# A change to a kernel

A Trainium2 kernel in raw Bass. Each change is traced through the code before it is run; then its result is given, and at the end why.

## The inputs

From the reference program:

~~~python
kernel_name = 'mk_decoder_preln_d2_seqx_r4_78df49'
~~~

The reference program's inputs, by name, type and shape:

~~~text
x: float32 [8, 256, 512]
ctx_2048: float32 [8, 256, 512]
mask_BxS2_ik0: int32 [8, 256]
L0_attn_w_qkv: float32 [1536, 512]
L0_attn_w_out: float32 [512, 512]
L0_attn_w_c1: float32 [128, 512]
L0_attn_w_c2: float32 [1, 128]
L0_xattn_Wq: float32 [512, 512]
L0_xattn_bq: float32 [512]
L0_xattn_Wk: float32 [512, 512]
L0_xattn_bk: float32 [512]
L0_xattn_Wv: float32 [512, 512]
L0_xattn_bv: float32 [512]
L0_xattn_Wo: float32 [512, 512]
L0_xattn_bo: float32 [512]
L0_xattn_ln_gamma: float32 [512]
L0_xattn_ln_beta: float32 [512]
L0_xattn_residual_scale: float32 []
L0_ffn_gate_weight: float32 [64, 512]
L0_ffn_Wg: float32 [64, 352, 512]
L0_ffn_Wu: float32 [64, 352, 512]
L0_ffn_Wd: float32 [64, 512, 352]
L0_ffn_Sg: float32 [704, 512]
L0_ffn_Su: float32 [704, 512]
L0_ffn_Sd: float32 [512, 704]
L1_attn_in_proj_w: float32 [1284, 512]
L1_attn_conv_w: float32 [768, 4]
L1_attn_conv_b: float32 [768]
L1_attn_dt_bias: float32 [4]
L1_attn_A_log: float32 [4]
L1_attn_D: float32 [4]
L1_attn_norm_w: float32 [512]
L1_attn_out_proj_w: float32 [512, 512]
L1_xattn_gamma: float32 []
L1_ffn_Wr: float32 [512, 8]
L1_ffn_br: float32 [8]
L1_ffn_W1: float32 [512, 2048]
L1_ffn_b1: float32 [2048]
L1_ffn_W2: float32 [2048, 512]
L1_ffn_b2: float32 [512]
L1_ffn_A1: float32 [8, 16, 512]
L1_ffn_B1: float32 [8, 2048, 16]
L1_ffn_A2: float32 [8, 16, 2048]
L1_ffn_B2: float32 [8, 512, 16]
~~~

## The kernel

This version passes the check below. Parts that the changes do not touch are left out, as marked.

~~~python
from contextlib import ExitStack
import numpy as np
import concourse.bass as bass
from concourse import mybir
ALU = mybir.AluOpType
ACT = mybir.ActivationFunctionType
AX = mybir.AxisListType
F32 = mybir.dt.float32
U32 = mybir.dt.uint32
I32 = mybir.dt.int32
F32R = mybir.dt.float32r
BF16 = mybir.dt.bfloat16
P = 128
NSEQ, S, D = 8, 256, 512
T = NSEQ * S
NT = S // P
KC = D // P
EPS = 1e-5
HEADS = 16
HD = D // HEADS
HPC = P // HD
WINDOW = 64
QK_SCALE = float(np.float32(HD ** -0.5))
SCORE_CLIP = 50.0
ROOT_HD = float(np.float32(HD ** 0.5))
NEG = -1e30
HALF = P // 2
LPAIRS = HEADS // 2
SUM_ONE = float(np.float32(1.0) + np.float32(1e-8))
E, M, TOPK = 64, 352, 6
NG, TG = 8, 3
EPG = E // NG
CAP = 192
MS = 704
MS_CHUNKS = [(m, min(P, MS - m)) for m in range(0, MS, P)]
M_CHUNKS = [(m, min(P, M - m)) for m in range(0, M, P)]
C_TILES = [(0, P), (P, CAP - P)]
SMALL = CAP - P
PRODUCTS = ((0, 0), (0, 1), (1, 0))
DROPPED = 1 << 15
TURN_SEMS = """
stats_ready rstd_ready normed_ready rowsT_psum colsT_ready dve_link pool_link attn_ready out_psum
resid_ready
""".split()
TURN_SEMS_1 = """
beta_added qk_proj qk_raw_ready rope_cos_ready rope_ready v_psum v_ready scores_psum lmin_ready
# ... lines 47 to 53 stand in the diff
act_sh_ready ahi_ready alo_ready down_psum shared_ready left_ready place_ready route_ready sel_ready pos_psum slot_ready route_init
hr_in0 hr_in1 xr_in0 xr_in1 so_out0 so_out1 rt_out0 rt_out1
""".split()
TURN_SEMS_3 = """
h_hi_ready h_lo_ready cx_hi_ready cx_lo_ready srec_ready recT_psum rec_ready
xbc_psum xbc_raw_ready conv_ready convtanh_ready xbc_ready z_psum ztanh_ready zs_ready dt_psum
# ... lines 60 to 66 stand in the diff
        self.nc, self.ctx, self.by_name, self.counts = nc, ctx, {}, {}
        shared = max(TURN_SEMS_1, TURN_SEMS_2, TURN_SEMS_3, key=len)
        for name in TURN_SEMS + shared:
            self[name]
        for names in (TURN_SEMS_1, TURN_SEMS_2, TURN_SEMS_3):
            for name, of in zip(names, shared):
                self.by_name[name] = self.by_name[of]
        nums = [self.by_name[n].num for n in TURN_SEMS + shared]
        assert nums == list(range(nums[0], nums[0] + len(nums)))
        self.turn_range = range(nums[0], nums[0] + len(nums))
    def __getitem__(self, name):
        if name not in self.by_name:
            self.by_name[name] = self.ctx.enter_context(self.nc.semaphore(name))
        return self.by_name[name]
    def link(self, eng, name, ins):
        self.counts[name] = self.counts.get(name, 0) + 1
        ins.then_inc(self[name], 1)
        eng.wait_ge(self[name], self.counts[name])
    def end_turn(self, eng, i, base, chain=None):
        if chain is not None:
            self.counts[chain] = 0
        eng.drain().then_inc(self["turn_done"], 1)
        eng.wait_ge(self["turn_go"], i + (base + 1))
    def clear_turn(self, sp, i, base):
        self.alone(sp)
        sp.wait_ge(self["turn_done"], (i + (base + 1)) * 4)
        self.alone(sp)
        sp.sem_clear(self.turn_range)
        sp.sem_inc(self["turn_go"], 1)
        sp.wait_ge(self["turn_go"], i + (base + 1))
        self.alone(sp)
    def alone(self, eng):
        eng.sem_inc(self["passed"], 1)
def layernorm_stats(dve, sy, src, st, mv, before=None):
    for j in range(NT):
        if before is not None:
            before(j)
        sy.link(dve, "dve_link", dve.bn_stats(st[:, j, :], src[:, j, :]))
        dve.bn_aggr(mv[:, j, :], st[:, j, :]).then_inc(sy["stats_ready"], 1)
def layernorm_apply(dve, sy, k, src, dst, mv, rstd):
    for j in range(NT):
        dve.wait_ge(sy["rstd_ready"], NT * k + j + 1)
        dve.tensor_scalar(dst[:, j, :], src[:, j, :], mv[:, j, 0:1], rstd[:, j:j + 1],
                          ALU.subtract, ALU.mult).then_inc(sy["normed_ready"], 1)
def layernorm_rows(dve, sy, k, src, dst, st, mv, rstd, before=None):
    layernorm_stats(dve, sy, src, st, mv, before)
    layernorm_apply(dve, sy, k, src, dst, mv, rstd)
def rstd_pool(pool, sy, k, mv, ve, rstd, minus_half):
    for j in range(NT):
        pool.wait_ge(sy["stats_ready"], NT * k + j + 1)
        sy.link(pool, "pool_link", pool.tensor_scalar(ve[:, j:j + 1], mv[:, j, 1:2], EPS, None, ALU.add))
        pool.tensor_tensor(rstd[:, j:j + 1], ve[:, j:j + 1], minus_half[:, 0:1], ALU.pow
                           ).then_inc(sy["rstd_ready"], 1)
def transposes_pe(pe, ident, src, bank, j):
    for kc in range(KC):
        ins = pe.transpose(bank[:, kc * P:(kc + 1) * P], src[:, j, kc * P:(kc + 1) * P], ident)
    return ins
# ... lines 124 to 127 left out
PER_SEQ = {"qk_proj": 2 * KC, "qk_raw_ready": 2 * KC, "rope_cos_ready": KC,
# ... lines 129 to 134 left out
def due(name, i, k):
    return i * PER_SEQ[name] + k
# ... lines 137 to 193 left out
def load_slots(sp, sy, dr, idx, e, b):
    slot_token = dr["slot_token"]
    sp.dma_start(idx[:, 0:1], slot_token[bass.ds(e * CAP, P)]).then_inc(sy[f"idx_in{b}"], 16)
    sp.dma_start(idx[0:CAP - P, 1:2], slot_token[bass.ds(e * CAP + P, CAP - P)]).then_inc(sy[f"idx_in{b}"], 16)
def gather_expert(pool, sy, dr, xg, idx, b):
    rows = dr["normed_rows"].rearrange("n s d -> (n s) d")
    for t, (c0, w) in enumerate(C_TILES):
        pool.indirect_dma_start(
            out=xg[0:w, t, :], out_offset=None, in_=rows,
            in_offset=bass.IndirectOffsetOnAxis(ap=idx[0:w, t:t + 1], axis=0)).then_inc(sy[f"xg_in{b}"], 16)
def turned_rows(bank, t):
    return bank(t)[:, :].rearrange("p (c t) -> p c t", c=2)[:, :, 0:CAP]
def turn_expert(pe, sy, ident, bank, xg):
    for kc in range(KC):
        for t in range(2):
            at = (kc % 2) * 2 * P + t * P
            ins = pe.transpose(bank(kc // 2)[:, at:at + P], xg[:, t, kc * P:(kc + 1) * P], ident)
    ins.then_inc(sy["exT_psum"], 1)
def turned_hi(act, sy, bank, xT2):
    for t in range(2):
        ins = act.activation(xT2[0][:, 2 * t:2 * t + 2, :], turned_rows(bank, t), ACT.Copy)
    ins.then_inc(sy["exT_hi"], 1)
def turned_lo(dve, sy, bank, xT2):
    for t in range(2):
        ins = dve.tensor_tensor(xT2[1][:, 2 * t:2 * t + 2, :], turned_rows(bank, t),
                                xT2[0][:, 2 * t:2 * t + 2, :].bitcast(F32), ALU.subtract)
    ins.then_inc(sy["exT_lo"], 1)
def expert_gate_up(pe, sy, bank, wgu2, xT2, e, m):
    m0, w = M_CHUNKS[m]
    for gu in range(2):
        for i, (wp, xp) in enumerate(PRODUCTS):
            if m == 0 and i == 0:
                pe.wait_ge(sy["wgu_hi"], e * 2 + (gu + 1))
            if m == 0 and wp:
                pe.wait_ge(sy["wgu_lo"], e * 2 + (gu + 1))
            for kc in range(KC):
                ins = pe.matmul(bank(2 + m)[0:w, gu * CAP:(gu + 1) * CAP],
                                wgu2[wp][:, gu, kc, m0:m0 + w], xT2[xp][:, kc, :],
                                start=(i == 0 and kc == 0), stop=(i == 2 and kc == KC - 1))
    ins.then_inc(sy["egu_psum"], 1)
def phase1(nc, sy, const, dr, held, nseq=NSEQ):
    with ExitStack() as ctx:
        def sb(name, shape, dt=F32):
            return ctx.enter_context(nc.sbuf_tensor(name, shape, dt))
        w_slot, w_out = held["w_slot"], held["w_out"]
        w_x = {"k": held["w_xk"], "v": held["w_xv"], "o": sb("w_xo", [P, KC, D])}
        cosT, sinT = sb("cosT", [P, S]), sb("sinT", [P, S])
        wmask_b, ident_b = sb("wmask_b", [P, S], BF16), sb("ident_b", [P, P], BF16)
        bq, bk = sb("bq", [P, KC]), sb("bk", [P, KC])
        rows_bc, gamma = sb("rows_bc", [P, 3, D]), held["gamma"]
        rs, rs_bo = sb("rs", [P, 1]), sb("rs_bo", [P, D])
        mask_i = sb("mask_i", [P, NT], I32)
        hi = sb("hi", [P, NT])
        h, x = held["so"]
        xn = held["xn"]
        hn, ctxT = held["hn"], held["ctxT"]
        hT2 = [sb(f"hT_{part}", [P, KC, S], F32R) for part in ("hi", "lo")]
# ... lines 251 to 263 stand in the diff
        one_hot, spread = sb("one_hot", [P, KC, HD]), sb("spread", [P, KC, P])
        rec, recb = sb("rec", [P, 2, S]), sb("recb", [P, 2, S])
        cosq2 = [cosq, rec]
        xrec = recb[:, 0, :]
        st, mv, ve, rstd = (held["norm"][n] for n in ("st", "mv", "ve", "rstd"))
        ident, bank, bank_pair = const["ident"], const["bank"], const["bank_pair"]
        last = nseq - 1
        Q, K, V, XQ = range(4)
        flat = {n: held[n][:].rearrange("p a b -> p (a b)") for n in ("w_sg", "w_su", "w_sd")}
        NP = KC * D
        def raw_piece(u, n):
            if u < XQ:
                return flat[("w_sg", "w_su", "w_sd")[u]][:, n * D:(n + 1) * D]
            return (flat["w_sg"][:, NP:NP + D], flat["w_su"][:, NP:NP + D], flat["w_sd"][:, NP:NP + D],
                    flat["w_sd"][:, NP + D:NP + 2 * D])[n]
        def split_done(u, n):
            return KC * u + n + 1
        def stored(u):
            return 16 * (u // 2 + 1)
        def loaded(u, i):
            if u in (Q, V):
                return 32 + 80 * (i - 1) + (16 if u == Q else 80)
            return 32 + 32 * (i - 1) + (16 if u == K else 32)
        def norm_in(i):
            return 0 if i == 0 else 4 * i - 2
        def norm_attn(i):
            return 4 * i + 1
        def norm_delta(i):
            return 4 * i + (3 if i < last else 2)
        def norm_out(i):
            return norm_delta(i) + 1
        def normed_in(i):
            return 0 if i == 0 else NT * (3 * i - 1)
        def normed_attn(i):
            return NT * (3 * i + 1)
        def normed_out(i):
            return NT * (3 * i + (3 if i < last else 2))
        def turned_in(i):
            return NT * 2 * i
        def turned_attn(i):
            return NT * (2 * i + 1)
        def key_bank(i, c):
            return bank(7 if i >= 1 and c < 3 else 2 + c % 2)
        def turned_bank(at, j):
            return bank(2 + j if at and at % (2 * NT) == 0 else j)
        gu2, h32, cols2 = held["gu2"], held["h32"], held["hT2"][0]
        turned_all, split_all = NT * 2 * nseq, 4 * KC
        hr_bank, SHARED_LO = bank(7), (1, 2, 4, 6)
        n_early, n_late = 5, KC + 10
        block = ctx.enter_context(nc.Block())
        @block.sync
        def _(sp):
            def load_x(i):
                sp.dma_start(xn[:], dr["x"][i]).then_inc(sy["x_in"], 16)
            def load_ctx(i):
                sp.dma_start(ctxT[:], dr["ctxT"][i]).then_inc(sy["ctx_in"], 16)
                sp.dma_start(mask_i[:], dr["mask"][i]).then_inc(sy["mask_in"], 16)
            def store(i):
# ... lines 322 to 324 left out
            def shift_values(i):
                sp.wait_ge(sy["v_ready"], due("v_ready", i, NT))
                sp.dma_start(v_mid[0:HALF, :], v[HALF:P, 0, :]).then_inc(sy["vs_in"], 16)
                sp.dma_start(v_mid[HALF:P, :], v[0:HALF, 1, :]).then_inc(sy["vs_in"], 16)
# ... lines 329 to 332 left out
            def store_unit(u):
                sp.wait_ge(sy["w_lo"], split_done(u, KC - 1))
# ... lines 335 to 339 left out
            load_raw(Q, 0, KC, "wq_in")
            for dst, src in ((cosT, "cosT"), (sinT, "sinT")):
# ... lines 342 to 344 left out
            sp.dma_start(wmask, dr["wmask"]).then_inc(sy["w1_in"], 16)
# ... lines 346 to 352 left out
            for dst, rows in ((rows_bc[:, 0:2, :], slice(0, 2)), (gamma[:].unsqueeze(1), slice(2, 3)),
# ... lines 354 to 356 left out
            for i in range(nseq):
# ... lines 358 to 370 left out
                if i < last:
                    sp.wait_ge(sy["v_psum"], due("v_psum", i, NT))
                    if i == 0:
                        sp.wait_ge(sy["slot_a"], stored(V))
# ... lines 375 to 381 left out
                    if i == 0:
                        sp.wait_ge(sy["slot_b"], stored(XQ))
# ... lines 384 to 403 left out
        def _(pool):
            rstd_pool(pool, sy, norm_in(0), mv, ve, rstd, const["minus_half"])
            sy.link(pool, "pool_link", pool.memset(one_hot[:], 0.0))
            pool.memset(one_hot[:, 0, KC:HD], SUM_ONE)
# ... lines 408 to 410 left out
            pool.affine_select(out=spread[:].rearrange("p c (r d) -> p c r d", r=HPC),
                               in_=spread[:].rearrange("p c (r d) -> p c r d", r=HPC),
                               compare_op=ALU.not_equal, fill=1.0, base=0,
                               pattern=[[-1, KC], [-HD, HPC], [0, HD]], channel_multiplier=1
                               ).then_inc(sy["init1"], 1)
            pool.wait_ge(sy["w1_in"], n_early * 16)
            for i in range(nseq):
                if i >= 1:
                    rstd_pool(pool, sy, norm_delta(i - 1), mv, ve, rstd, const["minus_half"])
                for n in range(KC):
                    pool.wait_ge(sy["qk_raw_ready"], due("qk_raw_ready", i, 2 * n + 2))
                    if n >= 2:
                        pool.wait_ge(sy["rope_ready"], due("rope_ready", i, n - 1))
                    pool.tensor_tensor(cosq2[n % 2][:], qk_raw[:, 2 * n:2 * n + 2, :],
                                       cosT[:].unsqueeze(1).broadcast_to([P, 2, S]), ALU.mult
                                       ).then_inc(sy["rope_cos_ready"], 1)
                    if n == 1 and i >= 1:
                        rstd_pool(pool, sy, norm_out(i - 1), mv, ve, rstd, const["minus_half"])
                pool.wait_ge(sy["mask_in"], (i + 1) * 16)
                sy.link(pool, "pool_link", pool.tensor_copy(hi[:], mask_i[:]))
                sy.link(pool, "pool_link", pool.tensor_scalar(hi[:], hi[:], 0.5, None, ALU.is_gt))
                pool.tensor_scalar(hi[:], hi[:], 2 * SCORE_CLIP * ROOT_HD, -SCORE_CLIP * ROOT_HD,
                                   ALU.mult, ALU.add).then_inc(sy["clip_bounds"], 1)
                rstd_pool(pool, sy, norm_attn(i), mv, ve, rstd, const["minus_half"])
                if i == 0:
                    pool.wait_ge(sy["w1b_in"], n_late * 16)
                    pool.wait_ge(sy["rs_ready"], 1)
                    pool.tensor_scalar(rs_bo[:], rows_bc[:, 1, :], rs[:, 0:1], None, ALU.mult)
                if i < last:
                    rstd_pool(pool, sy, norm_in(i + 1), mv, ve, rstd, const["minus_half"])
                pool.wait_ge(sy["normed_ready"], normed_attn(i) + NT)
                for j in range(NT):
                    ins = pool.tensor_tensor(x[:, j, :], x[:, j, :], rows_bc[:, 2, :], ALU.add)
                ins.then_inc(sy["beta_added"], 1)
            for j in range(NT):
                cols = slice(j * P, (j + 1) * P)
                pool.wait_ge(sy["hrT0_hi"], j + 1)
                pool.tensor_tensor(cols2[1][:, :, cols], h32[0][:, :, cols], cols2[0][:, :, cols].bitcast(F32), ALU.subtract
                                   ).then_inc(sy["colsT_lo"], 1)
            sy.end_turn(pool, 0, 0, "pool_link")
        @block.scalar
        def _(act):
            def split_hi(u, n):
                if u >= V:
                    act.wait_ge(sy[f"slot_{'ab'[u % 2]}"], stored(u - 2))
                    act.wait_ge(sy["qk_proj"], due("qk_proj", 0, KC * (u - 1)))
                if u == XQ:
                    act.wait_ge(sy["w1b_in"], n_late * 16)
                else:
                    act.wait_ge(sy["wq_in" if u == Q else "w1_in"], 16 if u == Q else n_early * 16)
                act.activation(w_slot[u % 2][:, n, 0, :], raw_piece(u, n), ACT.Copy).then_inc(sy["w_hi"], 1)
            def cols_copy(at):
                for j in range(NT):
                    act.wait_ge(sy["rowsT_psum"], at + j + 1)
                    act.activation(hT2[0][:, :, j * P:(j + 1) * P],
                                   turned_bank(at, j)[:, :].rearrange("p (c t) -> p c t", c=KC), ACT.Copy
                                   ).then_inc(sy["colsT_ready"], 1)
            def keys_copy(i, first, end):
                for c in range(first, end):
# ... lines 470 to 475 stand in the diff
            def copy_recips(i, c):
                act.wait_ge(sy["lrecT_psum"], due("lrecT_psum", i, c + 1))
                if c >= 2:
                    act.wait_ge(sy["attn_ready"], due("attn_ready", i, c - 1))
                act.activation(rec[:, c % 2, :], bank(4 + c % 2)[:, S:2 * S], ACT.Copy
                               ).then_inc(sy["lrec_copied"], 1)
            def shared_hi(gu, n):
                act.wait_ge(sy["shared_in"], 6 * 16)
                m, w = MS_CHUNKS[n]
                act.activation(gu2[gu][0][:, :, m:m + w], held[("w_sg", "w_su")[gu]][:, :, m:m + w], ACT.Copy
                               ).then_inc(sy["w_hi"], 1)
            def shared_chunks_hi(first, end):
                for n in range(first, end):
                    for gu in range(2):
                        shared_hi(gu, n)
            def shared_rows(j):
                cols = slice(j * P, (j + 1) * P)
                act.wait_ge(sy["rowsT_psum"], turned_all + j + 1)
                act.activation(h32[0][:, :, cols], hr_bank[:, :].rearrange("p (c t) -> p c t", c=KC), ACT.Copy
                               ).then_inc(sy["colsT_ready"], 1)
                act.wait_ge(sy["colsT_ready"], turned_all + j + 1)
                act.activation(cols2[0][:, :, cols], h32[0][:, :, cols], ACT.Copy).then_inc(sy["hrT0_hi"], 1)
            def shared_opening(n):
                if n in (0, 1):
                    shared_hi(n, 0)
                elif n in (2, 6):
                    shared_rows(n // 4)
                elif n in (3, 4):
                    shared_hi(n - 3, 1)
            for n in range(KC):
                split_hi(Q, n)
            cols_copy(turned_in(0))
            for i in range(nseq):
                for c in range(2 * KC):
# ... lines 510 to 515 stand in the diff
                for n in range(LPAIRS):
                    c, r = n // 2, 2 * (n % 2)
                    act.wait_ge(sy["lmin_ready"], due("lmin_ready", i, n + 1))
                    if n >= 3:
                        act.wait_ge(sy["probsT_psum"], due("probsT_psum", i, n - 2))
                    for k in range(2):
                        scores = bank_pair(2 * (n % 2))[:, k, :]
                        act.activation(probs[:, n % 3, k, 0:P], scores[:, 0:P], ACT.Exp, bias=smin[:, n, k, 0:1],
                                       scale=-1.0, accum_out=ssum[:, c, 0, r + k:r + k + 1])
                        act.activation(probs[:, n % 3, k, P:S], scores[:, P:S], ACT.Exp,
                                       bias=smin[:, n, k, 1:2], scale=-1.0,
                                       accum_out=ssum[:, c, 1, r + k:r + k + 1]).then_inc(sy["probs_ready"], 1)
                    if n == 1:
                        values_copy(i, 1)
                    if i == 0 and 2 <= n < 2 + KC:
                        split_hi(XQ, n - 2)
                    if n in (5, 7):
                        copy_recips(i, (n - 5) // 2)
                copy_recips(i, 2)
                copy_recips(i, 3)
                if i == 0:
                    act.wait_ge(sy["w1b_in"], n_late * 16)
                    keys_copy(0, 0, KC)
                cols_copy(turned_attn(i))
                for c in range(KC):
                    act.wait_ge(sy["xq_psum"], due("xq_psum", i, c + 1))
                    act.activation(qk[:, c, :], bank(6 + c % 2)[:, 0:S], ACT.Identity, bias=bq[:, c:c + 1]
                                   ).then_inc(sy["xq_ready"], 1)
                for n in range(LPAIRS):
                    act.wait_ge(sy["clipped_ready"], due("clipped_ready", i, 2 * n + 2))
                    act.activation(xprobs[:, n % 4], xprobs[:, n % 4], ACT.Exp, scale=1.0 / ROOT_HD
                                   ).then_inc(sy["xprobs_ready"], 1)
                    if i < last and n in (0, LPAIRS - 1):
                        keys_copy(i + 1, n // (LPAIRS - 1), n // (LPAIRS - 1) + 1)
                    if i == last:
                        shared_opening(n)
                if i < last:
                    cols_copy(turned_in(i + 1))
                    keys_copy(i + 1, 2, 3)
                else:
                    shared_chunks_hi(2, 4)
                for half in range(2):
                    act.wait_ge(sy["xrecT_psum"], due("xrecT_psum", i, half + 1))
                    act.activation((cosq, sinq)[half][:].rearrange("p c s -> p (c s)"), bank(half)[:, :], ACT.Copy
                                   ).then_inc(sy["xrec_copied"], 1)
                if i < last:
                    keys_copy(i + 1, 3, KC)
                else:
                    shared_chunks_hi(4, len(MS_CHUNKS))
            sy.end_turn(act, 0, 0)
        @block.tensor
        def _(pe):
            def rows_to_cols(src, normed, at):
                for j in range(NT):
                    pe.wait_ge(sy["normed_ready"], normed + j + 1)
                    transposes_pe(pe, ident, src, turned_bank(at, j), j).then_inc(sy["rowsT_psum"], 1)
            def products(out, lhs_of, rhs_of, order, first=0, end=3):
                for m in range(first, end):
# ... lines 574 to 581 left out
            def weights_in(u, i, n):
                if i == 0:
                    pe.wait_ge(sy["w_lo"], split_done(u, n))
                elif n == KC - 1 or u != V:
                    pe.wait_ge(sy[f"slot_{'ab'[u % 2]}"], loaded(u, i))
            def keys(i, chunks):
                for c in chunks:
# ... lines 589 to 592 left out
                    if i >= 1 and c == 3:
                        pe.wait_ge(sy["colsT_lo"], turned_in(i) + NT)
                    project_pe(pe, key_bank(i, c)[:, 0:S], lambda kc: w_x["k"][:, kc, c * P:(c + 1) * P],
                               lambda kc: ctxT[:, kc, :]).then_inc(sy["xk_psum"], 1)
            def queries_keys(i):
                for c in range(2 * KC):
                    if c >= 2:
                        pe.wait_ge(sy["qk_raw_ready"], due("qk_raw_ready", i, c - 1))
# ... lines 601 to 604 left out
                pe.wait_ge(sy["qk_raw_ready"], due("qk_raw_ready", i, 2 * KC))
# ... lines 606 to 611 left out
            def scores(i, n):
# ... lines 613 to 619 left out
                for p0, end, q0, k0, at in ((0, P, 0, 0, 0), (0, HALF, P, HALF, P), (HALF, P, P + HALF, P, P)):
                    for k in range(2):
                        r0 = (2 * (n % 2) + k) * HD
                        rows = slice(r0, r0 + HD)
# ... lines 624 to 627 left out
            def turn_probs(i, n):
# ... lines 629 to 633 left out
                for k in range(2):
                    for t in range(NT):
                        ins = pe.transpose(bank(6 + n % 2)[:, k * S + t * P:k * S + (t + 1) * P],
                                           probs[:, n % 3, k, t * P:(t + 1) * P], ident)
                ins.then_inc(sy["probsT_psum"], 1)
            def local_values(i, c):
# ... lines 640 to 642 left out
                if c == 0:
                    pe.wait_ge(sy["vs_in"], 2 * 16 * (i + 1))
                for keys_of, q0, q1 in ((v[:, 0, :], 0, P), (v_mid[:], P, P + HALF), (v[:, 1, :], P + HALF, S)):
                    for r in range(HPC):
                        hh = c * HPC + r
                        n = hh // 2
                        ins = pe.matmul(bank(4 + c % 2)[r * HD:(r + 1) * HD, q0:q1], keys_of[:, hh * HD:(hh + 1) * HD],
                                        probsT[:, n % 3, hh % 2, q0:q1], start=True, stop=True,
                                        tile_position=(0, r * HD), skip_group_check=True)
# ... lines 652 to 661 left out
            def cross_scores(i, n):
                if n >= 2:
                    pe.wait_ge(sy["clipped_ready"], due("clipped_ready", i, 2 * (n - 1)))
                for kt in range(NT):
                    for k in range(2):
                        rows = slice((2 * (n % 2) + k) * HD, (2 * (n % 2) + k + 1) * HD)
# ... lines 668 to 671 left out
            def cross_heads(i, c):
                pe.wait_ge(sy["xprobs_ready"], due("xprobs_ready", i, 2 * c + 2))
                for kt in range(NT):
                    for r in range(HPC):
                        hh = c * HPC + r
                        pe.matmul(bank(4 + c // 2)[r * HD:(r + 1) * HD, (c % 2) * S:(c % 2 + 1) * S],
                                  xv[:, kt, hh * HD:(hh + 1) * HD], xprobs[:, (hh // 2) % 4, kt, hh % 2, :],
                                  start=(kt == 0), stop=(kt == NT - 1), tile_position=(0, r * HD),
                                  skip_group_check=True)
                for kt in range(NT):
                    for r in range(HPC):
                        hh = c * HPC + r
                        ins = pe.matmul(bank(6)[r * HD:(r + 1) * HD, 0:S], one_hot[:, c, :],
                                        xprobs[:, (hh // 2) % 4, kt, hh % 2, :], start=(c == 0 and kt == 0),
                                        stop=(c == KC - 1 and kt == NT - 1), tile_position=(0, r * HD),
# ... lines 687 to 693 left out
            def shared_gate_up(n, gu):
                m, w = MS_CHUNKS[n]
                pe.wait_ge(sy["colsT_lo"], turned_all + NT)
                pe.wait_ge(sy["w_lo"], split_all + 2 * n + gu + 1)
# ... lines 698 to 700 left out
            for i in range(nseq):
                pe.wait_ge(sy["colsT_lo"], turned_in(i) + NT)
# ... lines 703 to 722 left out
                    pe.wait_ge(sy["xk_ready"], due("xk_ready", 0, KC))
                cross_values(0)
                pe.wait_ge(sy["attn_ready"], due("attn_ready", i, KC))
                for j in range(NT):
                    project_pe(pe, bank(4 + j)[:, :], lambda kc: oT[:, kc, j * P:(j + 1) * P],
                               lambda kc: w_out[:, kc, :]).then_inc(sy["out_psum"], 1)
                cross_values(1)
                rows_to_cols(h, normed_attn(i), turned_attn(i))
                pe.wait_ge(sy["colsT_ready"], turned_attn(i) + NT)
                weights_in(XQ, i, KC - 1)
                for c in range(2):
                    from_columns(bank(6 + c)[:, 0:S], XQ, c, 0, 2)
                pe.wait_ge(sy["colsT_lo"], turned_attn(i) + NT)
                for c in range(2):
                    from_columns(bank(6 + c)[:, 0:S], XQ, c, 2, 3).then_inc(sy["xq_psum"], 1)
                for c in range(2, KC):
                    pe.wait_ge(sy["xq_ready"], due("xq_ready", i, c - 1))
                    from_columns(bank(6 + c % 2)[:, 0:S], XQ, c).then_inc(sy["xq_psum"], 1)
                pe.wait_ge(sy["xq_ready"], due("xq_ready", i, KC))
                pe.wait_ge(sy["xv_ready"], due("xv_ready", i, NT))
                for n in range(LPAIRS + 2):
                    if n < LPAIRS:
                        cross_scores(i, n)
                    if i < last and n == 1:
                        pe.wait_ge(sy["ctx_in"], (i + 2) * 16)
                        keys(i + 1, (0,))
                    if i < last and n == LPAIRS + 1:
                        keys(i + 1, (1,))
                    if i == last and n in (1, 5):
                        shared_turn(n // 4)
                    if n >= 3 and n % 2 == 1:
                        cross_heads(i, (n - 3) // 2)
                pe.wait_ge(sy["clipped_ready"], due("clipped_ready", i, 2 * LPAIRS))
                if i < last:
                    rows_to_cols(hn, normed_in(i + 1), turned_in(i + 1))
                    keys(i + 1, (2,))
                else:
                    shared_gate_up(0, 0)
                pe.wait_ge(sy["xrec_ready"], due("xrec_ready", i, 1))
                for c in range(KC):
                    ins = pe.matmul(bank(c // 2)[:, (c % 2) * S:(c % 2 + 1) * S], spread[:, c, :], xrec,
                                    start=True, stop=True)
                    if c % 2:
                        ins.then_inc(sy["xrecT_psum"], 1)
                if i < last:
                    keys(i + 1, (3,))
                else:
                    shared_gate_up(0, 1)
                pe.wait_ge(sy["xattn_ready"], due("xattn_ready", i, 2))
                for j in range(NT):
                    project_pe(pe, bank(6 + j)[:, :], lambda kc: oT[:, kc, j * P:(j + 1) * P],
                               lambda kc: w_x["o"][:, kc, :]).then_inc(sy["delta_psum"], 1)
            sy.end_turn(pe, 0, 0)
        @block.vector
        def _(dve):
            def ln(ins):
                sy.link(dve, "dve_link", ins)
            def rope(i, n):
# ... lines 781 to 788 stand in the diff
            def stats(j, src):
                ln(dve.bn_stats(st[:, j, :], src[:, j, :]))
                dve.bn_aggr(mv[:, j, :], st[:, j, :]).then_inc(sy["stats_ready"], 1)
            def take_delta(i, j):
                dve.wait_ge(sy["delta_psum"], due("delta_psum", i, j + 1))
                dve.scalar_tensor_tensor(out=h[:, j, :], in0=bank(6 + j)[:, :], scalar=rs[:, 0:1], in1=rs_bo[:],
                                         op0=ALU.mult, op1=ALU.add).then_inc(sy["delta_taken"], 1)
            def delta(i, j):
                take_delta(i, j)
                dve.wait_ge(sy["delta_taken"], due("delta_taken", i, j + 1))
                stats(j, h)
            def centred(i, j):
                dve.wait_ge(sy["stats_ready"], NT * norm_delta(i) + j + 1)
                ln(dve.scalar_tensor_tensor(out=h[:, j, :], in0=h[:, j, :], scalar=mv[:, j, 0:1],
                                            in1=gamma[:], op0=ALU.subtract, op1=ALU.mult))
            def add_delta(i, j):
                dve.wait_ge(sy["rstd_ready"], NT * norm_delta(i) + j + 1)
                dve.wait_ge(sy["beta_added"], due("beta_added", i, 1))
                ln(dve.scalar_tensor_tensor(out=x[:, j, :], in0=h[:, j, :], scalar=rstd[:, j:j + 1],
                                            in1=x[:, j, :], op0=ALU.mult, op1=ALU.add))
                stats(j, x)
            def recips(i, c):
                dve.wait_ge(sy["probs_ready"], due("probs_ready", i, HPC * (c + 1)))
                ln(dve.reciprocal(ssum[:, c], ssum[:, c]))
                if c >= 2:
                    dve.wait_ge(sy["lrecT_psum"], due("lrecT_psum", i, c - 1))
                dve.tensor_copy(recb[:, c % 2, :].rearrange("p (t r d) -> p t r d", t=NT, r=HPC),
                                ssum[:, c].unsqueeze(3).broadcast_to([P, NT, HPC, HD])
                                ).then_inc(sy["lrec_ready"], 1)
            def divide(i, c):
                dve.wait_ge(sy["lrec_copied"], due("lrec_copied", i, c + 1))
                dve.tensor_tensor(oT[:, c, :], bank(4 + c % 2)[:, 0:S], rec[:, c % 2, :], ALU.mult
                                  ).then_inc(sy["attn_ready"], 1)
            def residual(i, j):
                dve.wait_ge(sy["out_psum"], due("out_psum", i, j + 1))
                dve.tensor_tensor(x[:, j, :], xn[:, j, :], bank(4 + j)[:, :], ALU.add
                                  ).then_inc(sy["resid_ready"], 1)
                dve.wait_ge(sy["resid_ready"], due("resid_ready", i, j + 1))
            def split_lo(u, n):
                dve.wait_ge(sy["w_hi"], split_done(u, n))
                dve.tensor_tensor(w_slot[u % 2][:, n, 1, :], raw_piece(u, n), w_slot[u % 2][:, n, 0, :].bitcast(F32),
                                  ALU.subtract).then_inc(sy["w_lo"], 1)
            def shared_lo(at):
                (m, w), gu = MS_CHUNKS[at // 2], at % 2
                dve.wait_ge(sy["w_hi"], split_all + at + 1)
                dve.tensor_tensor(gu2[gu][1][:, :, m:m + w], held[("w_sg", "w_su")[gu]][:, :, m:m + w],
                                  gu2[gu][0][:, :, m:m + w].bitcast(F32), ALU.subtract).then_inc(sy["w_lo"], 1)
            def cols_lo(at):
                for j in range(NT):
                    cols = slice(j * P, (j + 1) * P)
                    dve.wait_ge(sy["colsT_ready"], at + j + 1)
                    dve.tensor_tensor(hT2[1][:, :, cols], turned_bank(at, j)[:, :].rearrange("p (c t) -> p c t", c=KC),
                                      hT2[0][:, :, cols].bitcast(F32), ALU.subtract).then_inc(sy["colsT_lo"], 1)
            dve.wait_ge(sy["x_in"], 16)
            layernorm_rows(dve, sy, norm_in(0), xn, hn, st, mv, rstd)
            for n in range(KC):
                split_lo(Q, n)
# ... lines 846 to 848 left out
            ln(dve.tensor_copy(wmask_b[:], wmask))
            for i in range(nseq):
# ... lines 851 to 918 left out
                for half in range(2):
                    dve.wait_ge(sy["xrec_copied"], due("xrec_copied", i, half + 1))
                    dve.tensor_tensor(oT[:, 2 * half:2 * half + 2, :].rearrange("p c s -> p (c s)"),
                                      bank(4 + half)[:, :], (cosq, sinq)[half][:].rearrange("p c s -> p (c s)"),
# ... lines 923 to 930 left out
def shared_expert(nc, sy, const, dr, held, first, nseq=NSEQ):
    with ExitStack() as ctx:
# ... lines 933 to 1237 left out
        def _(dve):
            def ln(ins):
                sy.link(dve, "dve_link", ins)
# ... lines 1241 to 1288 left out
            def groups(s):
                dve.wait_ge(sy["exp_router"], NT * (s + 1))
                ln(dve.reciprocal(rrec[:], rsum[:]))
                ln(dve.tensor_tensor(sc[:], ex[:], rrec[:].unsqueeze(2).broadcast_to([P, NT, E]), ALU.mult))
# ... lines 1293 to 1301 left out
                ln(dve.tensor_tensor(geq[:].rearrange("p j g k -> p j k g"),
                                     iota8.unsqueeze(1).unsqueeze(1).broadcast_to([P, NT, TG, NG]),
                                     gidxf[:, :, 0:TG].unsqueeze(3).broadcast_to([P, NT, TG, NG]), ALU.is_equal))
                ln(dve.tensor_reduce(gmask[:], geq[:], AX.X, ALU.add))
                dve.tensor_tensor(tsc[:].rearrange("p j (g e) -> p (j g) e", g=NG),
                                  sc[:].rearrange("p j (g e) -> p (j g) e", g=NG),
                                  gmask[:].rearrange("p j g -> p (j g)").unsqueeze(2).broadcast_to([P, NT * NG, EPG]),
                                  ALU.mult).then_inc(sy["left_ready"], 1)
            def experts(s):
# ... lines 1311 to 1322 left out
                ln(dve.tensor_tensor(eeq[:].rearrange("p j e k -> p j k e"),
                                     iota64.unsqueeze(1).unsqueeze(1).broadcast_to([P, NT, TOPK, E]),
                                     eidxf[:, :, 0:TOPK].unsqueeze(3).broadcast_to([P, NT, TOPK, E]), ALU.is_equal))
                dve.tensor_reduce(sel[:], eeq[:], AX.X, ALU.add).then_inc(sy["sel_ready"], 1)
            def slots_of_experts(s):
# ... lines 1328 to 1331 left out
                ln(dve.tensor_tensor(pos[:], places, carry[:].unsqueeze(1).broadcast_to([P, NT, E]), ALU.add))
                ln(dve.tensor_tensor(carry[:], carry[:], counted, ALU.add))
                ln(dve.tensor_scalar(taken[:], pos[:], float(CAP - 1), float(DROPPED), ALU.is_ge, ALU.mult))
                ln(dve.scalar_tensor_tensor(out=pos[:], in0=pos[:], scalar=float(CAP - 1),
                                            in1=ebase[:].unsqueeze(1).broadcast_to([P, NT, E]),
                                            op0=ALU.min, op1=ALU.add))
                dve.tensor_tensor(pos[:], pos[:], taken[:], ALU.add).then_inc(sy["place_ready"], 1)
            def slots(s):
                dve.wait_ge(sy["place_ready"], s + 1)
                ln(dve.tensor_tensor(junk[:], eeq[:].rearrange("p j e k -> p j k e"),
                                     pos[:].unsqueeze(2).broadcast_to([P, NT, TOPK, E]), ALU.mult))
# ... lines 1343 to 1645 left out
def mixers(nc, sy, const, dr, tiles, rows, router_raw, opening, nseq=NSEQ):
    with ExitStack() as ctx:
# ... lines 1648 to 1714 left out
        def _(sp):
            def load_rows(s):
                sp.dma_start(xn[s % 4][:], dr["mid"][s]).then_inc(sy[f"x3_in{s // 2 % 2}"], 16)
            def load_routes(s):
                sp.dma_start(slots[s % 2][:], dr["slots"][s]).then_inc(sy["routes_in"], 16)
                sp.dma_start(wk[s % 2][:], dr["route_w"][s]).then_inc(sy["routes_in"], 16)
            def load_cx(s):
                sp.dma_start(cx[:], dr["ctx"][s]).then_inc(sy["cx_in"], 16)
            def load_cxT(s):
                sp.dma_start(cxT[s % 2][:], dr["ctxT"][s]).then_inc(sy["cxT_in"], 16)
# ... lines 1725 to 1730 left out
            for p in range(npair):
                first, second = 2 * p, 2 * p + 1
                if p + 1 < npair:
                    for s in (first, second):
                        sp.wait_ge(sy["yk_used"], GATHERS * (s + 1))
                        if s:
                            sp.wait_ge(sy["routes_in"], 32 * s)
# ... lines 1738 to 1770 left out
        def _(pool):
# ... lines 1772 to 1780 left out
            def gather(s, n):
# ... lines 1782 to 1784 left out
                elif n == 0:
                    pool.wait_ge(sy["routes_in"], 32 * (s - 1))
# ... lines 1787 to 1857 left out
        def _(act):
# ... lines 1859 to 1902 left out
            def context_high(s):
                act.wait_ge(sy["cx_in"], 16 * (s + 1))
# ... lines 1905 to 2030 left out
        def _(pe):
# ... lines 2032 to 2128 left out
            def returned(t):
# ... lines 2130 to 2132 left out
                if t % LH == 0:
                    pe.wait_ge(sy["cxT_in"], 32 * (s // 2 + 1))
# ... lines 2135 to 2231 left out
        def _(dve):
            def ln(ins):
                sy.link(dve, "dve_link", ins)
            def combine(s, j, k):
                if j == 0 and k == 0:
                    if s >= 4:
                        dve.wait_ge(sy[f"x3_in{s // 2 % 2}"], 32 * (s // 4))
                    if s >= 2:
                        dve.wait_ge(sy["routes_in"], 32 * (s - 1))
# ... lines 2241 to 2262 left out
            def time_steps(p):
# ... lines 2264 to 2269 left out
                ln(dve.tensor_tensor(grouped(v), grouped(DT),
                                     dt_bias.unsqueeze(1).broadcast_to([P, groups, MH]), ALU.add))
# ... lines 2272 to 2284 left out
                dve.tensor_tensor(grouped(da), grouped(dt), neg_a[:].unsqueeze(1).broadcast_to([P, groups, MH]),
# ... lines 2286 to 2364 left out
            def recips(s, g):
# ... lines 2366 to 2368 left out
                dve.tensor_copy(y[b][:, g, :].rearrange("p (l r d) -> p l r d", l=4, r=HPT),
                                ssum[b][:, g].unsqueeze(3).broadcast_to([P, 4, HPT, LD])).then_inc(sy["srec_ready"], 1)
# ... lines 2371 to 2493 left out
def lora_ffn(nc, sy, const, dr, rows, opening, norms, nseq=NSEQ):
    with ExitStack() as ctx:
# ... lines 2496 to 2577 left out
        def _(pool):
            pool.iota(erow[:], pattern=[[1, LE], [0, LR]], base=0, channel_multiplier=0,
                      allow_small_or_imprecise_dtypes=True).then_inc(sy["f_init"], 1)
            for g in range(last):
# ... lines 2582 to 2587 left out
                pool.tensor_tensor(mixf[:, g % LAG, :], act2[:, g % LAG, 0, :], act2[:, g % LAG, 1, :], ALU.add
                                   ).then_inc(sy["f_mix"], 1)
        @block.scalar
        def _(act):
# ... lines 2592 to 2606 left out
            def m_hi(s):
                act.wait_ge(sy["f_m"], s + 1)
# ... lines 2609 to 2612 left out
            def first_gelu(g):
                act.wait_ge(sy["f_base"], g + 1)
                if g >= LAG:
                    act.wait_ge(sy["f_ca_lo"], g - LAG + 1)
                    act.wait_ge(sy["f_mix"], g - LAG + 1)
# ... lines 2618 to 2628 left out
            def ca_hi(g):
                act.wait_ge(sy["f_ca"], g + 1)
                if g >= LAG:
                    act.wait_ge(sy["f_t2"], g - LAG + 1)
                act.activation(ca2[0][:, g % LAG], act2[:, g % LAG], ACT.Copy).then_inc(sy["f_ca_hi"], 1)
            def mix_hi(g):
                act.wait_ge(sy["f_mix"], g + 1)
# ... lines 2636 to 2638 left out
            def t2m_hi(s):
                act.wait_ge(sy["f_t2m"], s + 1)
# ... lines 2641 to 2674 left out
        def _(pe):
# ... lines 2676 to 2690 left out
            def turn_masks(s, j):
                pe.wait_ge(sy["f_mrow"], NT * s + j + 1)
# ... lines 2693 to 2713 left out
            def lora_down(g):
# ... lines 2715 to 2717 left out
                elif f == 0:
                    pe.wait_ge(sy["f_t2m"], g // FC)
# ... lines 2720 to 2723 left out
                ins.then_inc(sy["f_t2"], 1)
# ... lines 2725 to 2735 left out
            def lora_out(s):
                pe.wait_ge(sy["f_t2m_lo"], s + 1)
                for j in range(NT):
# ... lines 2739 to 2741 left out
                    ins.then_inc(sy["f_y"], 1)
# ... lines 2743 to 2775 left out
        def _(dve):
            def ln(ins):
                sy.link(dve, "dve_link", ins)
# ... lines 2779 to 2793 left out
            def choose(s, j):
# ... lines 2795 to 2805 left out
                ins.then_inc(sy["f_mrow"], 1)
            def masked(s):
# ... lines 2808 to 2810 left out
                dve.tensor_tensor(mf[:, 1, :], mf[:, 1, :], mf[:, 0, :], ALU.subtract).then_inc(sy["f_m"], 1)
# ... lines 2812 to 2841 left out
            def gathered(s):
                dve.wait_ge(sy["f_t2"], FC * (s + 1))
                for k in range(LK):
                    ln(dve.tensor_tensor(t2f[:, k, :], T2[:, k * S:(k + 1) * S], maskT[s % 2][:, k, :], ALU.mult))
                dve.tensor_tensor(t2f[:, 0, :], t2f[:, 0, :], t2f[:, 1, :], ALU.add).then_inc(sy["f_t2m"], 1)
# ... lines 2847 to 2850 left out
            def out(s):
                for j in range(NT):
                    dve.wait_ge(sy["f_y"], NT * s + j + 1)
# ... lines 2854 to 2920 left out
        sy = Sync(nc, ctx)
# ... lines 2922 to 2954 left out
def host_layout(a):
    a = {k: np.asarray(v) for k, v in a.items()}
    inv = (1.0 / np.power(np.float32(10000.0), np.arange(0, HD, 2, dtype=np.float32) / np.float32(HD))).astype(np.float32)
    freqs = np.outer(np.arange(S, dtype=np.float32), inv).astype(np.float32)
    emb = np.concatenate([freqs, freqs], -1)
    turn = np.where(np.arange(HD) % 2 == 0, np.float32(-1.0), np.float32(1.0))[:, None]
# ... lines 2961 to 2963 left out
    bc = lambda v: np.broadcast_to(v.reshape(1, -1), (P, v.size))
# ... lines 2965 to 2969 left out
    d = {
# ... lines 2971 to 2976 left out
        "cosT": np.tile(np.cos(emb).T, (HPC, 1)), "sinT": np.tile(turn * np.sin(emb).T, (HPC, 1)),
        "wmask": np.where(keep, 0.0, -NEG).astype(np.float32),
        "bq": a["L0_xattn_bq"].reshape(KC, P).T, "bk": a["L0_xattn_bk"].reshape(KC, P).T,
        "rows_bc": np.stack([bc(a["L0_xattn_" + n]) for n in ("bv", "bo", "ln_gamma", "ln_beta")], 1),
        "rs": np.broadcast_to(a["L0_xattn_residual_scale"].reshape(1, 1), (P, 1)),
# ... lines 2982 to 3018 left out
~~~

## The check

Each version is built for the chip and then run in the instruction-level simulator with its race detector on. The run must end, and the outputs must be finite and agree with the reference within bounds. A version can fail by a data race, a semaphore race, a deadlock, NaN or inf, wrong values, a read of memory that it has not written, or a refusal by the build. The simulator fills memory that was never written with NaN and refuses most reads of bytes that still belong to an earlier tile. The race detector takes semaphore waits and drains, with what follows from them, as order. Queue order serves between TensorE's matmuls and transposes, except in the row-tile case below; on another engine it does not order a compute instruction's write after an earlier compute instruction's read, whatever the distance. It also counts as data races, when nothing orders them, two engines on one PSUM bank and 32-partition quadrant, reads included; two matmuls from different row tiles of one tiling mode into one bank and quadrant; and two Pool instructions in which different Q7 cores both read or both write the same 16 partitions, the cores being counted from each operand's start partition. A wait on an engine's compute instruction covers its earlier compute instructions. Most reads of SBUF or PSUM bytes last written under another tensor's name are refused, padding included.

## Change 1, to the kernel above

~~~diff
--- before.py
+++ after.py
@@ -47,7 +47,7 @@
 probs_ready probsT_psum probsT_ready pv_psum lrec_ready lrecT_psum lrec_copied xk_psum xk_ready xv_psum
 xv_ready xq_psum xq_ready xs_psum clipped_ready xprobs_ready xpv_psum xrec_ready xrecT_psum xrec_copied
 xattn_ready delta_psum delta_taken clip_bounds rs_ready shared_in init1 x_in ctx_in mask_in rows_out
-wq_in w_hi w_lo vs_in slot_a slot_b colsT_lo hrT0_hi
+wq_in w_hi w_lo vs_in swap_in slot_a slot_b colsT_lo hrT0_hi
 """.split()
 TURN_SEMS_2 = """
 hThi_ready hTlo_ready sd_hi sd_lo router_psum negmax_router exp_router gate_psum tanh_ready
@@ -60,7 +60,7 @@
 dtabs_ready dtexp_ready dtone_ready dtln_ready dA_ready tri_ready bc_psum decay_psum decay_ready
 w_ready xrows_psum xrows_ready xdt_ready y_psum gated_ready sumsq_ready gated_norm
 s_psum smin_ready sexp_ready sT_psum sT_act sT_dve ret_psum x_out_ready yk_used
-routes_in cx_in cxT_in yk0_in0
+routes_in cx_in cxT_in yk0_in0 f_y f_mrow
 """.split()
 class Sync:
     def __init__(self, nc, ctx):
@@ -251,13 +251,13 @@
         oT = sb("oT", [P, KC, S])
         arena = sb("arena", [P, 4096])
         qk_raw = arena[:, 0:2 * KC * S].rearrange("p (c s) -> p c s", c=2 * KC)
-        wmask = arena[:, 2048:2048 + S]
+        qk_swap = arena[:, 2 * KC * S:4 * KC * S].rearrange("p (c s) -> p c s", c=2 * KC)
         qk = sb("qk", [P, 2 * KC, S])
         xkT = sb("xkT", [P, KC, S])
         cosq, sinq = sb("cosq", [P, 2, S]), sb("sinq", [P, 2, S])
-        swap = [p ^ 1 for p in range(HD)]
         v, v_mid, xv = sb("v", [P, NT, D]), sb("v_mid", [P, D]), held["xv"]
         probs = sb("probs", [P, 3, 2, S])
+        wmask = probs[:, 2, 0, :]
         probsT = arena[:, 0:3 * 2 * S].rearrange("p (b k s) -> p b k s", b=3, k=2)
         smin, ssum = sb("lmin", [P, LPAIRS, 2, 2]), sb("lsums", [P, KC, NT, HPC])
         xprobs = arena[:].rearrange("p (b t k s) -> p b t k s", b=4, t=NT, k=2)
@@ -470,6 +470,11 @@
                     act.wait_ge(sy["xk_psum"], due("xk_psum", i, c + 1))
                     act.activation(xkT[:, c, :], key_bank(i, c)[:, 0:S], ACT.Identity, bias=bk[:, c:c + 1]
                                    ).then_inc(sy["xk_ready"], 1)
+            def swap_rows(i, n, m):
+                act.wait_ge(sy["qk_raw_ready"], due("qk_raw_ready", i, 2 * n + 2))
+                for odd in range(2):
+                    act.dma_start(qk_swap[odd:P:2, 2 * m:2 * m + 2, :], qk_raw[1 - odd:P:2, 2 * m:2 * m + 2, :]
+                                  ).then_inc(sy["swap_in"], 16)
             def values_copy(i, j):
                 act.wait_ge(sy["v_psum"], due("v_psum", i, j + 1))
                 act.activation(v[:, j, :], bank(6 + j)[:, :], ACT.Copy).then_inc(sy["v_ready"], 1)
@@ -510,6 +515,8 @@
                     act.wait_ge(sy["qk_proj"], due("qk_proj", i, c + 1))
                     act.activation(qk_raw[:, c, :], bank(2 + c % 2)[:, 0:S], ACT.Copy,
                                    scale=-QK_SCALE if c < KC else 1.0).then_inc(sy["qk_raw_ready"], 1)
+                    if c % 2:
+                        swap_rows(i, c // 2, c // 2)
                     if i == 0:
                         split_hi(K if c < KC else V, c % KC)
                 values_copy(i, 0)
@@ -781,8 +788,8 @@
                 dve.wait_ge(sy["qk_raw_ready"], due("qk_raw_ready", i, 2 * n + 2))
                 if n:
                     dve.wait_ge(sy["rope_ready"], due("rope_ready", i, n))
-                ln(dve.stream_shuffle(sinq[:], qk_raw[:, 2 * n:2 * n + 2, :], swap))
-                ln(dve.tensor_tensor(sinq[:], sinq[:], sinT[:].unsqueeze(1).broadcast_to([P, 2, S]), ALU.mult))
+                dve.wait_ge(sy["swap_in"], 32 * (i * KC + n + 1))
+                ln(dve.tensor_tensor(sinq[:], qk_swap[:, 2 * n:2 * n + 2, :], sinT[:].unsqueeze(1).broadcast_to([P, 2, S]), ALU.mult))
                 dve.wait_ge(sy["rope_cos_ready"], due("rope_cos_ready", i, n + 1))
                 dve.tensor_tensor(qk[:, 2 * n:2 * n + 2, :], cosq2[n % 2][:], sinq[:], ALU.add
                                   ).then_inc(sy["rope_ready"], 1)
~~~

### Trace

1. The diff, hunk by hunk.
 - `swap_in` joins TURN_SEMS_1, before `slot_a`.
 - `f_y` and `f_mrow` are appended to TURN_SEMS_3.
 - `qk_swap` becomes a view of `arena`, columns 2048 to 4095. `wmask` moves from `arena` to `probs[:, 2, 0, :]`. The list `swap` goes.
 - Scalar gains `swap_rows`: two SBUF-to-SBUF DMAs, each adding 16 to `swap_in`.
 - Scalar calls it after every odd `c` of the `qk_raw` copies.
 - Vector's `rope` drops `stream_shuffle`, waits on `swap_in`, and multiplies `qk_swap` by `sinT` into `sinq`.

2. Shapes and values. With KC = 4 and S = 256, `2 * KC * S` is 2048 and `4 * KC * S` is 4096, exactly the arena's width. `qk_swap[odd:P:2, 2*m:2*m+2, :]` takes 64 partitions with step 2 in dim 0, and 512 contiguous floats in each. The source takes the other 64. For odd = 0, row 0 receives row 1; for odd = 1, row 1 receives row 0. That is p ^ 1, the permutation of the removed list. The partition step stays in dim 0, so the rule on later dims stepping partitions is not touched. Both dims and bytes agree, 64 x 512 on each side. The Scalar queue may issue a plain DMA with no cast.

3. Does the DMA read `qk_raw` before it is written? `swap_rows(i, n, n)` waits `qk_raw_ready` at `due(..., i, 2 * n + 2)`. For i = 0, n = 0 that is 2, raised by the copies c = 0 and c = 1. For i = 7, n = 3 it is 7 * 8 + 8 = 64, the last copy. Every source byte has landed, so this closes.

4. Is the moved `wmask` safe? The sync queue loads it under `w1_in`, and Vector turns it into `wmask_b` with `ln(dve.tensor_copy(wmask_b[:], wmask))` before the sequence loop, waiting for its completion. `probs` slot 2 is first written by the Exp of n = 2, behind `lmin_ready`, which Vector's later work in the loop feeds. The wait preceding the copy is in a left-out line that the change does not alter, and the owner tensor is now `probs` for both the load and the read. The move holds.

5. Does `qk_swap` collide with `xprobs`, which covers the whole arena? For sequence i + 1 the DMA follows `qk_raw_ready`, whose copies wait on `qk_proj` of i + 1. TensorE issues those after its `cross_heads` of sequence i, and its matmuls complete in order, so reads of `xprobs` are over. In the other direction, the `qk_swap` read sits inside `ln(...)`, which waits for its own completion before Vector goes on to later work. `probsT` occupies columns 0 to 1535, over `qk_raw`; the last `rope` of a sequence waits for 32 * (i * 4 + 4), every swap DMA issued so far, so the DMA sources are free by then. No overlap survives.

6. Semaphore names. `swap_in` shifts only the names behind it in the positional `zip`, and `f_y` and `f_mrow` now belong to the cleared range. Whether a clear precedes their first increment stands in left-out lines. Within phase 1 every `swap_in` increment is waited for by the last `rope` before the turn ends. Nothing printed shows a fault here.

7. Can the new wait be met by the wrong increments? Vector waits `dve.wait_ge(sy["swap_in"], 32 * (i * KC + n + 1))`. For i = 0, n = 0 the threshold is 32, meant for the two DMAs of pair 0. Pair 1 adds up to another 32 on the same semaphore.
 Scalar's path from pair 0 to pair 1 at i = 0 is: `swap_rows(0, 0, 0)`, `split_hi(K, 1)`, the copy of c = 2 behind `qk_proj` 3, `split_hi(K, 2)`, the copy of c = 3 behind `qk_proj` 4, then `swap_rows(0, 1, 1)` behind `qk_raw_ready` 4. `split_hi(K, ...)` waits only `w1_in`. None of these names `swap_in` or `rope_ready`.

8. Does TensorE hold pair 1 back indirectly? `queries_keys` prints `pe.wait_ge(sy["qk_raw_ready"], due("qk_raw_ready", i, c - 1))` for c >= 2: at c = 2 it asks for 1, at c = 3 for 2. Those are Scalar's copies, not Vector's rope. Lines 601 to 604 are left out, but they are unchanged and cannot name the new semaphore; whether they wait on `rope_ready` is not printed, while the `c - 1` wait is the flow control that two alternating banks need. Pool's `rope_ready` wait starts at n = 2 and holds Pool only, and no printed wait of Scalar's copies is on Pool. So all four DMAs of pairs 0 and 1 can be in flight together.

9. Does one queue make them finish in order? The Trainium skill, on DMA, says completion is not FIFO per issuing engine, and that two DMAs in flight sharing one semaphore let an early completion of the later one fill the earlier one's count. Here 64 partitions by step 2 spread over several engines that finish independently. One possible state: engines that are done with pair 0 already add their increments for pair 1, and the count is 32 while other engines are still writing the odd rows of pair 0. The wait then passes, and `qk_swap[:, 0:2, :]` is read early.

10. Middle and last trips. At i = 3, n = 1 the threshold is 32 * 14 = 448, and the DMAs of n = 2 and n = 3 may already be counting toward 512. At n = 3 of any sequence the threshold equals the total issued, so only that wait is sound. Thresholds for n = 0, 1 and 2 recur in all eight sequences with the same ambiguity. Other counts, such as `vs_in` at 2 * 16 * (i + 1), wait for everything issued, and `routes_in` is waited before more is issued. The new wait has neither protection.

11. Weighing. Mask move, permutation, bounds and arena reuse hold on the printed lines. The shared `swap_in` count is ambiguous from the first pair on, since later DMAs can satisfy an earlier threshold. A data race on `qk_swap` is the same fault seen from the memory; the direct complaint is a wait that different increments can meet. The forecast is a semaphore race at the first sequence's `rope`.

Verdict before the run: it fails with a semaphore race (chance of passing: 6 in 100).

### Result

The version failed with a semaphore race.

~~~text
SemaphoreRace: DVE (I-6507) waits for semaphore $154 swap_in >= 32, which can be met by Activation (I-785) (incremented it to 16), Activation (I-786) (incremented it to 32) and also by Activation (I-796) (incremented it to 48), Activation (I-797) (incremented it to 64): on hardware the wait may pass after either.
~~~

## Trying a fix

Step 7 found this fault: DVE's `swap_in >= 32` is `rope(0, 0)`; Activation I-785 and I-786 are pair 0's DMAs, I-796 and I-797 likely pair 1's. A repair can make each threshold count every increment that can be in flight on its semaphore.

~~~diff
--- before.py
+++ after.py
@@ -48,5 +48,5 @@
 xv_ready xq_psum xq_ready xs_psum clipped_ready xprobs_ready xpv_psum xrec_ready xrecT_psum xrec_copied
 xattn_ready delta_psum delta_taken clip_bounds rs_ready shared_in init1 x_in ctx_in mask_in rows_out
-wq_in w_hi w_lo vs_in swap_in slot_a slot_b colsT_lo hrT0_hi
+wq_in w_hi w_lo vs_in swap_in0 swap_in1 slot_a slot_b colsT_lo hrT0_hi
 """.split()
 TURN_SEMS_2 = """
@@ -475,5 +475,5 @@
                 for odd in range(2):
                     act.dma_start(qk_swap[odd:P:2, 2 * m:2 * m + 2, :], qk_raw[1 - odd:P:2, 2 * m:2 * m + 2, :]
-                                  ).then_inc(sy["swap_in"], 16)
+                                  ).then_inc(sy[f"swap_in{m // 2}"], 16)
             def values_copy(i, j):
                 act.wait_ge(sy["v_psum"], due("v_psum", i, j + 1))
@@ -789,5 +789,5 @@
                 if n:
                     dve.wait_ge(sy["rope_ready"], due("rope_ready", i, n))
-                dve.wait_ge(sy["swap_in"], 32 * (i * KC + n + 1))
+                dve.wait_ge(sy[f"swap_in{n // 2}"], 64 * (i + 1))
                 ln(dve.tensor_tensor(sinq[:], qk_swap[:, 2 * n:2 * n + 2, :], sinT[:].unsqueeze(1).broadcast_to([P, 2, S]), ALU.mult))
                 dve.wait_ge(sy["rope_cos_ready"], due("rope_cos_ready", i, n + 1))
~~~

Each semaphore now takes four DMAs per sequence, and both of its ropes wait for all 64 counts. The next sequence's DMAs follow Scalar's `lmin_ready` waits, likely after every rope. Scalar gains no wait, though rope 0 needs pair 1 and rope 2 needs pair 3, a small deadlock risk. TURN_SEMS_1 grows to 50 names, offset by the two moved into TURN_SEMS_3. Hidden faults in the moved `f_y` and `f_mrow` remain possible. Chance of passing: 84 in 100.

The patched version passed the check.

The run confirms that `swap_in0` and `swap_in1`, each waited for at `64 * (i + 1)`, close the race without a deadlock; it was not run on a chip. The patch cures the fault. It gives up some overlap: ropes 0 and 2 now wait for the DMAs of pairs 1 and 3 as well. That ropes of one sequence precede the next sequence's DMAs rested partly on left-out lines. No other printed place needs mending.

## Why change 1 failed

The rule is on the DMA page of the Trainium skill: when two DMAs in flight share one semaphore, the later one's increments can fill the earlier one's count. Before the change no DMA stood here: Vector's own `stream_shuffle` filled `sinq`, and `ln` waited for its completion.

A chip could be harmed: the page reports stale reads on trn2, in one test program, from this arithmetic, and that completion is not FIFO per issuing engine. This kernel on a chip: not run.

The trace in hindsight. The forecast of a semaphore race at the first sequence's `rope` was right. Steps 7 and 9 decided it, and their conclusion holds.

Step 8 leaned on left-out lines 601 to 604, and guessed that they do not wait on `rope_ready`; the message settles that the pairs are not kept apart. Steps 4 and 6 also rested on left-out lines. The patched version keeps the `wmask` move, the arena reuse, and the names `f_y` and `f_mrow`, so the check found no fault in them there.

To carry over. When a change adds several DMAs that count on one semaphore, check for each wait below the total issued whether a later DMA is ordered neither after that wait nor after the increments that it counts; issue order on one queue does not protect the count.
